# A change to a kernel

A Trainium2 kernel in Tile. Each change is traced through the code before it is run; then its result is given, and at the end why.

## The inputs

The reference program's inputs, by name, type and shape:

~~~text
L0_attn_x: float32 [4, 512, 128]
L0_attn_W_in: float32 [256, 128]
L0_attn_conv_w: float32 [128, 1, 5]
L0_attn_conv_b: float32 [128]
L0_attn_a_param: float32 [128]
L0_attn_W_out: float32 [128, 128]
L0_attn_ln_w: float32 [128]
L0_attn_ln_b: float32 [128]
L0_ffn_router_W: float32 [128, 8]
L0_ffn_router_b: float32 [8]
L0_ffn_W1: float32 [8, 128, 512]
L0_ffn_b1: float32 [8, 512]
L0_ffn_W2: float32 [8, 512, 128]
L0_ffn_b2: float32 [8, 128]
L1_attn_Wq: float32 [128, 1024]
L1_attn_Wk: float32 [128, 512]
L1_attn_Wv: float32 [128, 512]
L1_attn_Wo: float32 [1024, 128]
L1_ffn_Wqkv: float32 [6, 128, 3072]
L1_ffn_q_scale: float32 [6, 64]
L1_ffn_k_scale: float32 [6, 64]
L1_ffn_Wo: float32 [6, 1024, 128]
L1_ffn_ln_g: float32 [6, 128]
L1_ffn_ln_b: float32 [6, 128]
L1_ffn_W1: float32 [6, 128, 682]
L1_ffn_b1: float32 [6, 682]
L1_ffn_W2: float32 [6, 341, 128]
L1_ffn_b2: float32 [6, 128]
~~~

## The kernel

This version passes the check below. Parts that the changes do not touch are left out, as marked.

~~~python
from contextlib import ExitStack
import concourse.bass as bass
import concourse.tile as tile
from concourse import mybir
from concourse._compat import with_exitstack
from concourse.masks import make_identity
F32 = mybir.dt.float32
BF16 = mybir.dt.bfloat16
AF = mybir.ActivationFunctionType
ALU = mybir.AluOpType
AX = mybir.AxisListType
PSUM = bass.MemoryType.PSUM
P = 128
B, T, D = 4, 512, 128
NC = T // P
EPS = 1e-5
MASKED = -(2.0**100)
NE, DFF = 8, 512
NFC = DFF // P
NH, NKV = 8, 4
GSCALE = 128.0**-0.5
DEPTH, HEADS, DH, WIN = 6, 16, 64, 32
INNER = HEADS * DH
DI = 341
DI_CH = ((0, 128), (128, 128), (256, 85))
QB = 64
KB = WIN + QB
SW = WIN + P
QK_SCALE = 8.0
V_CONVW, V_CONVB, V_A, V_EB1 = 0, 5, 6, 7
V_LNG = V_EB1 + NE * NFC
V_LNB = V_LNG + DEPTH
V_B2 = V_LNB + DEPTH
V_B1 = V_B2 + DEPTH
NV = V_B1 + DEPTH * 6
R_LNW, R_LNB, R_RB = 0, 128, 256
R_QS = R_RB + NE
R_KS = R_QS + DEPTH * DH
NR = R_KS + DEPTH * DH
C_COS, C_SIN = 0, 512
C_ROT = 1024
C_DESC = C_ROT + 4 * NC * DH
NCONST = C_DESC + NE
M_BAND = 4 * KB
NM = 2 * M_BAND + T
@with_exitstack
def fused(ctx: ExitStack, tc: tile.TileContext, a: dict, out: bass.AP):
    nc = tc.nc
    cp = ctx.enter_context(tc.tile_pool(name="const", bufs=1))
    sm = ctx.enter_context(tc.tile_pool(name="small", bufs=4))
    xp = ctx.enter_context(tc.tile_pool(name="resid", bufs=1))
    pp = ctx.enter_context(tc.tile_pool(name="psum", bufs=2, space=PSUM))
    def psum(tag, name):
        return pp.tile([P, 2, 512] if tag == "S" else [P, 512], F32, tag=tag, name=name)
    turn = [0]
    def evac(o, i):
        turn[0] += 1
        if turn[0] % 3:
            nc.scalar.copy(o, i)
        else:
            nc.vector.tensor_copy(o, i)
    def chunks(x):
        return x.rearrange("p (c d) -> p c d", c=NC)
    vec = cp.tile([P, NV], F32, name="vec")
    row = cp.tile([P, NR], F32, name="row")
    cst = cp.tile([P, NCONST], F32, name="cst")
    ident = cp.tile([P, P], F32, name="ident")
    make_identity(nc, ident)
    ident_h = cp.tile([P, P], BF16, name="ident_h")
    nc.vector.tensor_copy(ident_h, ident)
    neg_half = cp.tile([P, 1], F32, name="neg_half")
    nc.vector.memset(neg_half, -0.5)
    mask_h = cp.tile([P, NM], BF16, name="mask_h")
    bands = [mask_h[:, i * M_BAND : (i + 1) * M_BAND] for i in range(2)]
    causal = mask_h[:, 2 * M_BAND :]
    def vcol(n, rows=P, base=0):
        return vec[base : base + rows, n : n + 1]
    xA = [xp.tile([P, NC, D], F32, name=f"xA{b}") for b in range(B)]
    def layernorm(o, i, tag):
        st = sm.tile([P, NC, 6], F32, tag="ln_st", name=f"st_{tag}")
        mv = sm.tile([P, NC, 2], F32, tag="ln_mv", name=f"mv_{tag}")
        rs = sm.tile([P, NC], F32, tag="ln_rs", name=f"rs_{tag}")
        for c in range(NC):
            nc.vector.bn_stats(st[:, c, :], i[:, c, :])
            nc.vector.bn_aggr(mv[:, c, :], st[:, c, :])
        nc.vector.tensor_scalar(rs, mv[:, :, 1], EPS, None, ALU.add)
        nc.gpsimd.tensor_tensor(rs, rs, neg_half.to_broadcast([P, NC]), ALU.pow)
        for c in range(NC):
            nc.vector.tensor_scalar(
                o[:, c, :], i[:, c, :], mv[:, c, 0:1], rs[:, c : c + 1], ALU.subtract, ALU.mult
            )
    def transposed(i, tag):
        tp = psum("tr", f"tp_{tag}")
        for c in range(NC):
            nc.tensor.transpose(tp[:, c * P : (c + 1) * P], i[:, c, :], ident)
        return tp
    lwp = ctx.enter_context(tc.tile_pool(name="w_l", bufs=2))
    before_l = ctx.enter_context(ExitStack())
    xq = before_l.enter_context(tc.tile_pool(name="resid_b", bufs=1))
    xB = [xq.tile([P, NC, D], F32, name=f"xB{b}") for b in range(B)]
    gwp = before_l.enter_context(tc.tile_pool(name="w_g", bufs=1))
    with ExitStack() as stage:
        wp = stage.enter_context(tc.tile_pool(name="w_a", bufs=1))
        wk = stage.enter_context(tc.tile_pool(name="a", bufs=2))
        win = wp.tile([P, 2 * D], F32, name="win")
        nc.sync.dma_start(win, a["win"])
        xT = wp.tile([P, B, T], F32, name="xT")
        x_in = []
        for b in range(B):
            nc.sync.dma_start(xT[:, b, :], a["xT"][:, b * T : (b + 1) * T])
            x_in.append(wp.tile([P, NC, D], F32, name=f"x_in{b}"))
            nc.scalar.dma_start(x_in[b], a["x"][b].rearrange("(c p) d -> p c d", p=P))
            if b == 0:
                nc.sync.dma_start(vec, a["vec"])
                wout = wp.tile([P, D], F32, name="wout")
                nc.scalar.dma_start(wout, a["wout"])
                nc.scalar.dma_start(row, a["row"].to_broadcast([P, NR]))
        rw = wp.tile([P, NE], F32, name="rw")
        nc.scalar.dma_start(rw, a["rw"])
        eb2 = wp.tile([NE, D], F32, name="eb2")
# ... lines 121 to 123 left out
        ew1 = [wp.tile([P, DFF], F32, name=f"ew1_{e}") for e in range(NE)]
        ew2 = [wp.tile([P, NFC, D], F32, name=f"ew2_{e}") for e in range(NE)]
# ... lines 126 to 128 left out
        gwq = gwp.tile([P, NH * D], F32, name="gwq")
        nc.sync.dma_start(gwq, a["gwq"])
        gwk = gwp.tile([P, NKV * D], F32, name="gwk")
        nc.sync.dma_start(gwk, a["gwk"])
        gwv = gwp.tile([P, NKV * D], F32, name="gwv")
        nc.sync.dma_start(gwv, a["gwv"])
        gwo = gwp.tile([P, NH, D], F32, name="gwo")
        nc.sync.dma_start(gwo, a["gwo"].rearrange("(h p) d -> p h d", p=P))
        decay = wp.tile([P, 1], F32, name="decay")
# ... lines 138 to 140 left out
        def gated_scan(b):
# ... lines 142 to 145 left out
            g = wk.tile([P, T], F32, tag="g", name=f"g{b}")
            nc.scalar.activation(g, gate, AF.Sigmoid)
            vp = wk.tile([P, T + 4], F32, tag="vp", name=f"vp{b}")
# ... lines 149 to 151 left out
            v = wk.tile([P, T], F32, tag="v", name=f"v{b}")
# ... lines 153 to 158 left out
            y = wk.tile([P, T], F32, tag="y", name=f"y{b}")
# ... lines 160 to 163 left out
        def gated_out(b, y):
# ... lines 165 to 170 left out
            r = wk.tile([P, NC, D], F32, tag="r", name=f"r{b}")
            nc.vector.tensor_tensor(r, chunks(o), x_in[b], ALU.add)
            n = wk.tile([P, NC, D], F32, tag="n", name=f"n{b}")
# ... lines 174 to 185 left out
        def each(x):
            return x[:, :, None].to_broadcast([P, NC, NE])
        def route(b):
            x1T = wk.tile([P, T], F32, tag="x1T", name=f"x1T{b}", bufs=B)
# ... lines 190 to 196 left out
            pr = wk.tile([P, NC, NE], F32, tag="pr", name=f"pr{b}", bufs=B)
            sel = sm.tile([P, NC, NE], F32, tag="sel", name=f"sel{b}")
            m = sm.tile([P, NC], F32, tag="m", name=f"m{b}")
# ... lines 200 to 217 left out
            gT = wk.tile([NE, T], F32, tag="gT", name=f"gT{b}")
# ... lines 219 to 225 left out
            acc = wk.tile([P, NC, D], F32, tag="acc", name=f"acc{b}", bufs=B)
            nc.vector.tensor_tensor(acc, chunks(bias), xA[b], ALU.add)
            return x1T, pr, acc
        def expert_in(b, e, x1T):
            hT = wk.tile([P, NFC, T], F32, tag="hT", name=f"hT{b}_{e}")
# ... lines 231 to 240 left out
            return hT
        def expert_out(b, e, hT, pr, acc):
            y = psum("S", f"y{b}_{e}")
            for c in range(NC):
# ... lines 245 to 256 left out
        todo = [(b, e) for b in range(B) for e in range(NE)]
# ... lines 258 to 266 left out
    with ExitStack() as stage:
        wk = stage.enter_context(tc.tile_pool(name="g", bufs=2))
        def rotated(w, xT, tag):
            q = psum("mm", f"rq_{tag}")
            nc.tensor.matmul(q, lhsT=w, rhs=xT, start=True, stop=True)
            t1 = wk.tile([P, T], F32, tag="t1", name=f"t1_{tag}")
            t2 = wk.tile([P, T], F32, tag="t2", name=f"t2_{tag}")
            o = wk.tile([P, T], F32, tag="rot", name=f"rot_{tag}", bufs=6)
# ... lines 275 to 283 left out
        def project(b, h):
            if h == 0:
                x2T = wk.tile([P, T], F32, tag="x2T", name=f"x2T{b}")
                evac(x2T, transposed(xB[b], f"x2_{b}"))
                V = wk.tile([P, NC, NKV * D], F32, tag="V", name=f"V{b}")
                for c in range(NC):
                    v = psum("mm", f"v{b}_{c}")
                    nc.tensor.matmul(
                        v, lhsT=x2T[:, c * P : (c + 1) * P], rhs=gwv, start=True, stop=True
                    )
                    evac(V[:, c, :], v)
                oT = wk.tile([P, NH, T], F32, tag="oT", name=f"oT{b}", bufs=1)
                batch[b] = {"x": x2T, "V": V, "o": oT}
            s = batch[b]
            kv = h // (NH // NKV)
            if h % (NH // NKV) == 0:
                s["k", kv] = rotated(gwk[:, kv * D : (kv + 1) * D], s["x"], f"k{b}_{kv}")
            s["q", h] = rotated(gwq[:, h * D : (h + 1) * D], s["x"], f"q{b}_{h}")
        def softmax(b, h):
            s = batch[b]
            qT, kT = s["q", h], s["k", h // (NH // NKV)]
            m = sm.tile([P, NC], F32, tag="m", name=f"gm{b}_{h}")
            nb = sm.tile([P, NC], F32, tag="nb", name=f"gnb{b}_{h}")
            su = sm.tile([P, NC], F32, tag="su", name=f"gsu{b}_{h}")
            pr = wk.tile([P, NC, T], F32, tag="gpr", name=f"gp{b}_{h}")
            for i2 in range(NC // 2):
                S = psum("S", f"gs{b}_{h}_{i2}")
                for i1 in range(2):
                    i = 2 * i2 + i1
                    n = (i + 1) * P
                    sc = S[:, i1, 0:n]
                    nc.tensor.matmul(
                        sc, lhsT=ident_h, rhs=causal[:, T - n :], start=True, stop=False
                    )
                    nc.tensor.matmul(
                        sc, lhsT=qT[:, i * P : n], rhs=kT[:, 0:n], start=False, stop=True
                    )
                    nc.vector.tensor_reduce(m[:, i : i + 1], sc, AX.X, ALU.max)
                    nc.vector.tensor_scalar(
                        nb[:, i : i + 1], m[:, i : i + 1], -GSCALE, None, ALU.mult
                    )
                    nc.scalar.activation(
                        pr[:, i, 0:n], sc, AF.Exp, bias=nb[:, i : i + 1], scale=GSCALE,
                        accum_out=su[:, i : i + 1],
                    )
            nc.vector.reciprocal(su, su)
            for i in range(NC):
                n = (i + 1) * P
                nc.vector.tensor_scalar(
                    pr[:, i, 0:n], pr[:, i, 0:n], su[:, i : i + 1], None, ALU.mult
                )
            s["p", h] = pr
        def weigh(b, h):
            s = batch[b]
            kv = h // (NH // NKV)
            pr = s["p", h]
            o = psum("mm", f"go{b}_{h}")
            pT = []
            for j in range(NC + 1):
                if j < NC:
                    pt = psum("tr", f"gpt{b}_{h}_{j}")
                    for i in range(j, NC):
                        nc.tensor.transpose(
                            pt[:, i * P : (i + 1) * P], pr[:, i, j * P : (j + 1) * P], ident
                        )
                    pT.append(wk.tile([P, T], F32, tag="pT", name=f"gpT{b}_{h}_{j}", bufs=4))
                    evac(pT[j][:, j * P :], pt[:, j * P :])
                if j:
                    k = j - 1
                    nc.tensor.matmul(
                        o[:, k * P :], lhsT=s["V"][:, k, kv * D : (kv + 1) * D],
                        rhs=pT[k][:, k * P :], start=k == 0, stop=k == NC - 1,
                    )
            evac(s["o"][:, h, :], o)
            if h < NH - 1:
                return
            y = psum("mm", f"gy{b}")
            for c in range(NC):
                for k in range(NH):
                    nc.tensor.matmul(
                        y[:, c * P : (c + 1) * P], lhsT=s["o"][:, k, c * P : (c + 1) * P],
                        rhs=gwo[:, k, :], start=k == 0, stop=k == NH - 1,
                    )
            r = wk.tile([P, NC, D], F32, tag="r", name=f"gr{b}")
            nc.vector.tensor_tensor(r, chunks(y), xB[b], ALU.add)
            layernorm(xA[b], r, f"g{b}")
        todo = [(b, h) for b in range(B) for h in range(NH)]
# ... lines 371 to 378 left out
    with ExitStack() as stage:
        sp = stage.enter_context(tc.tile_pool(name="l_state", bufs=1))
        wk = stage.enter_context(tc.tile_pool(name="l", bufs=2))
        sA = [sp.tile([P, T + 1], F32, name=f"sA{b}") for b in range(B)]
        HALVES = ((0, 0), (64, 1))
        def half(b, h):
            lo, off = HALVES[h]
            return sA[b][lo : lo + 64, off : off + T]
# ... lines 387 to 391 left out
        vr = [sp.tile([P, HEADS, DH + 1], F32, name=f"vr{i}") for i in range(2)]
        vk = [[sp.tile([KB, HEADS, DH + 1], F32, name=f"vk{i}_{k}") for k in range(2)] for i in range(2)]
        for v in vr:
            nc.vector.memset(v[:, :, DH : DH + 1], 1.0)
        for v in vk:
            nc.vector.memset(v[0], 0.0)
        def weights(l):
            w = {}
            w["qkv"] = lwp.tile([P, 3 * INNER], F32, tag="wqkv", name=f"wqkv{l}")
            w["o"] = lwp.tile([P, INNER // P, D], F32, tag="wo", name=f"lwo{l}")
            w["1"] = lwp.tile([P, 2 * DI], F32, tag="w1", name=f"lw1{l}")
            w["2"] = lwp.tile([P, 3, D], F32, tag="w2", name=f"lw2{l}")
            nc.sync.dma_start(w["qkv"], a["lwqkv"][l])
            nc.sync.dma_start(w["o"], a["lwo"][l].rearrange("(c p) d -> p c d", p=P))
            nc.sync.dma_start(w["1"], a["lw1"][l])
            nc.sync.dma_start(
                w["2"][:, 0:2, :], a["lw2"][l, 0:256, :].rearrange("(c p) d -> p c d", p=P)
            )
            nc.sync.dma_start(w["2"][0:85, 2, :], a["lw2"][l, 256:DI, :])
            w["rot"] = lwp.tile([P, 4, NC, DH], F32, tag="rot", name=f"rot{l}")
            for k in range(4):
                s0 = (R_QS if k < 2 else R_KS) + l * DH
                s = row[:, s0 : s0 + DH]
                src = cst[:, C_ROT + k * NC * DH : C_ROT + (k + 1) * NC * DH]
                src = src.rearrange("p (c d) -> p c d", c=NC)
                if k % 2 == 0:
                    nc.gpsimd.tensor_tensor(
                        w["rot"][:, k], src, s[:, None, :].to_broadcast([P, NC, DH]), ALU.mult
                    )
                else:
                    for to, of in ((0, 32), (32, 0)):
                        nc.gpsimd.tensor_tensor(
                            w["rot"][:, k, :, to : to + 32], src[:, :, to : to + 32],
                            s[:, None, of : of + 32].to_broadcast([P, NC, 32]), ALU.mult,
                        )
            return w
        def heads(x):
            return x.rearrange("p (h d) -> p h d", d=DH)
        def swapped(x):
            return x.rearrange("p (h two d) -> p h two d", two=2, d=32)
        class Chunk:
            def __init__(self, n, l, b, c, w, last, oT):
                self.b, self.c, self.w, self.last, self.oT = b, c, w, last, oT
                self.tag = f"{l}_{b}_{c}"
                self.cols = slice(c * P, (c + 1) * P)
                self.xs = sA[b][:, self.cols]
                self.V = vr[n % 2]
                self.VK = vk[n % 2]
                self.ss = sm.tile([P, 2 * HEADS], F32, tag="ss", name=f"ss{self.tag}")
                self.rot = {}
                self.S = {}
                self.soft = {}
                self.pT = {}
            def rotate(self, j):
                tag = f"{self.tag}_{j}"
                q = psum("mm", f"q{tag}")
                nc.tensor.matmul(
                    q, lhsT=self.xs, rhs=self.w["qkv"][:, j * 512 : (j + 1) * 512],
                    start=True, stop=True,
                )
                sq = wk.tile([P, 512], F32, tag="sq", name=f"sq{tag}")
                nc.scalar.activation(sq, q, AF.Square)
                nc.vector.tensor_reduce(
                    self.ss[:, j * 8 : j * 8 + 8], heads(sq), AX.X, ALU.add
                )
                cs = self.w["rot"][:, 2 * (j // 2), self.c, :]
                sn = self.w["rot"][:, 2 * (j // 2) + 1, self.c, :]
                t1 = wk.tile([P, 512], F32, tag="t1", name=f"lt1{tag}")
                t2 = wk.tile([P, 512], F32, tag="t2", name=f"lt2{tag}")
                nc.vector.tensor_tensor(
                    heads(t1), heads(q), cs[:, None, :].to_broadcast([P, 8, DH]), ALU.mult
                )
                sn = sn.rearrange("p (two d) -> p two d", two=2)
                nc.vector.tensor_tensor(
                    swapped(t2), swapped(q)[:, :, ::-1, :],
                    sn[:, None].to_broadcast([P, 8, 2, 32]), ALU.mult,
                )
                self.rot[j] = wk.tile([P, 512], F32, tag="rotd", name=f"ro{tag}", bufs=5)
                nc.gpsimd.tensor_tensor(self.rot[j], t1, t2, ALU.add)
            def norms(self, j, name, square):
                r = sm.tile([P, HEADS], F32, tag=name, name=f"{name}{self.tag}")
                nc.vector.tensor_scalar(
                    r, self.ss[:, j * HEADS : (j + 1) * HEADS], 1e-24, square, ALU.max, ALU.mult
                )
                nc.gpsimd.tensor_tensor(r, r, neg_half.to_broadcast([P, HEADS]), ALU.pow)
                return r
            def scale_keys(self):
                r = self.norms(1, "rk", 1.0)
                for j in range(2):
                    k = heads(self.rot[2 + j])
                    nc.gpsimd.tensor_tensor(
                        k, k, r[:, j * 8 : j * 8 + 8, None].to_broadcast([P, 8, DH]), ALU.mult
                    )
            def scale_queries(self):
                self.rq = self.norms(0, "rn", QK_SCALE**-2)
            def values(self):
                for j in range(2):
                    v = psum("mm", f"lv{self.tag}_{j}")
                    nc.tensor.matmul(
                        v, lhsT=self.xs, rhs=self.w["qkv"][:, (4 + j) * 512 : (5 + j) * 512],
                        start=True, stop=True,
                    )
                    nc.scalar.copy(self.V[:, j * 8 : j * 8 + 8, 0:DH], heads(v))
                if self.c:
                    nc.sync.dma_start(self.VK[0][0:WIN], self.last.V[P - WIN :])
                nc.sync.dma_start(self.VK[0][WIN:], self.V[0:QB])
                nc.sync.dma_start(self.VK[1], self.V[QB - WIN :])
            def turn(self):
                self.qT = wk.tile([P, HEADS // 2, P], F32, tag="qT", name=f"qT{self.tag}")
                self.kT = wk.tile([P, HEADS // 2, SW], F32, tag="kT", name=f"kT{self.tag}")
                if self.c:
                    nc.gpsimd.tensor_copy(self.kT[:, :, 0:WIN], self.last.kT[:, :, P:])
                else:
                    nc.gpsimd.memset(self.kT[:, :, 0:WIN], 0.0)
                for j in (2, 3, 0, 1):
                    tp = transposed(chunks(self.rot[j]), f"r{self.tag}_{j}")
                    if j < 2:
                        to = self.qT[:, 4 * j : 4 * j + 4, :]
                    else:
                        to = self.kT[:, 4 * j - 8 : 4 * j - 4, WIN:]
                    (nc.vector.tensor_copy if j == 2 else nc.scalar.copy)(to, chunks(tp))
            def scores(self):
                for g in range(2):
                    self.S[g] = psum("S", f"ls{self.tag}_{g}")[:, :, 0 : 4 * KB]
                    for par in range(2):
                        nc.tensor.matmul(
                            self.S[g][:, par], lhsT=ident_h, rhs=bands[min(self.c, 1)],
                            start=True, stop=False,
                        )
                for g in range(2):
                    S = self.S[g].rearrange("p a (s k) -> p a s k", s=4)
                    for s in range(4):
                        for blk in range(2):
                            for par in range(2):
                                lo, to = par * 64, blk * QB
                                nc.tensor.matmul(
                                    S[to : to + QB, par, s, :],
                                    lhsT=self.qT[lo : lo + 64, 4 * g + s, to : to + QB],
                                    rhs=self.kT[lo : lo + 64, 4 * g + s, to : to + KB],
                                    start=False, stop=s == 3,
                                )
                    self.S[g] = S
            def softmax(self, g):
                gt, S = f"{self.tag}_{g}", self.S[g]
                m = sm.tile([P, 4, 2], F32, tag="lm", name=f"lm{gt}")
                nc.vector.tensor_reduce(
                    m.rearrange("p s a -> p a s"), S, AX.X, ALU.max, negate=True
                )
                nb = sm.tile([P, 8], F32, tag="lnb", name=f"lnb{gt}")
                nc.vector.tensor_tensor(
                    nb, m.rearrange("p s a -> p (s a)"), self.rq[:, 8 * g : 8 * g + 8], ALU.mult
                )
                pr = wk.tile([P, 8, KB], F32, tag="lp", name=f"lp{gt}")
                for i in range(8):
                    nc.scalar.activation(
                        pr[:, i, :], S[:, i % 2, i // 2, :], AF.Exp,
                        bias=nb[:, i : i + 1], scale=self.rq[:, 8 * g + i : 8 * g + i + 1],
                    )
                self.soft[g] = pr
            def flip(self, g):
                pr = self.soft[g]
                pT = wk.tile([KB, 8, P], F32, tag="lpT", name=f"lpT{self.tag}_{g}")
                for k in range(2):
                    pt = psum("tr", f"lpt{self.tag}_{g}_{k}")
                    for i in range(4):
                        nc.tensor.transpose(
                            pt[0:KB, i * P : (i + 1) * P], pr[:, 4 * k + i, :], ident
                        )
                    (nc.scalar.copy if k else nc.vector.tensor_copy)(
                        pT[:, 4 * k : 4 * k + 4, :], chunks(pt[0:KB, :])
                    )
                self.pT[g] = pT
            def weigh(self, g):
                pT = self.pT[g]
                for k in range(2):
                    gt = f"{self.tag}_{g}_{k}"
                    o = psum("mm", f"lo{gt}")
                    o = o[:, 0 : 4 * (DH + 1)].rearrange("p (h d) -> p h d", h=4)
                    for i in range(4):
                        h = 8 * g + 4 * k + i
                        for blk in range(2):
                            to = blk * QB
                            nc.tensor.matmul(
                                o[to : to + QB, i, :], lhsT=pT[:, 4 * k + i, to : to + QB],
                                rhs=self.VK[blk][:, h, :], start=True, stop=True,
                            )
                    r = sm.tile([P, 4], F32, tag="lr", name=f"lr{gt}")
                    nc.vector.reciprocal(r, o[:, :, DH])
                    h0 = (8 * g + 4 * k) * DH
                    nc.vector.tensor_tensor(
                        heads(self.on[:, h0 : h0 + 256]), o[:, :, 0:DH],
                        r[:, :, None].to_broadcast([P, 4, DH]), ALU.mult,
                    )
            def finish(self):
                for j in range(2):
                    tp = transposed(chunks(self.on[:, j * 512 : (j + 1) * 512]), f"on{self.tag}_{j}")
                    nc.scalar.copy(self.oT[:, 4 * j : 4 * j + 4, self.cols], chunks(tp))
        def feedforward(l, b, w, oT):
            tag = f"{l}_{b}"
            y = psum("mm", f"ly{tag}")
            for j in range(INNER // P):
                nc.tensor.matmul(
                    y, lhsT=w["o"][:, j, :], rhs=oT[:, j, :], start=j == 0, stop=j == INNER // P - 1
                )
            for h in range(2):
                nc.vector.tensor_tensor(half(b, h), y[h * 64 : h * 64 + 64, :], half(b, h), ALU.add)
            yield
            tp = transposed(chunks(sA[b][:, 0:T]), f"f{tag}")
            n = wk.tile([P, NC, D], F32, tag="fn", name=f"fn{tag}")
            layernorm(n, chunks(tp), f"f{tag}")
            yield
            tp = transposed(n, f"fb{tag}")
            xn = wk.tile([P, T], F32, tag="xn", name=f"xn{tag}")
            nc.scalar.activation(xn, tp, AF.Identity, bias=vcol(V_LNB + l), scale=vcol(V_LNG + l))
            yield
            hT = wk.tile([P, 3, T], F32, tag="fh", name=f"fh{tag}", bufs=1)
            two = psum("S", f"fg{tag}")
            gates = [two[:, 0, :], two[:, 1, :], psum("mm", f"fg2{tag}")]
            for gate, (f0, fn) in zip(gates, DI_CH):
                nc.tensor.matmul(
                    gate[0:fn, :], lhsT=w["1"][:, DI + f0 : DI + f0 + fn], rhs=xn,
                    start=True, stop=True,
                )
            for k, (gate, (f0, fn)) in enumerate(zip(gates, DI_CH)):
                nc.scalar.activation(
                    hT[0:fn, k, :], gate[0:fn, :], AF.Gelu, bias=vcol(V_B1 + l * 6 + 3 + k, fn)
                )
            yield
            for k, (f0, fn) in enumerate(DI_CH):
                av = psum("mm", f"fa{tag}_{k}")
                nc.tensor.matmul(
                    av[0:fn, :], lhsT=w["1"][:, f0 : f0 + fn], rhs=xn, start=True, stop=True
                )
                nc.vector.scalar_tensor_tensor(
                    hT[0:fn, k, :], av[0:fn, :], vcol(V_B1 + l * 6 + k, fn), hT[0:fn, k, :],
                    ALU.add, ALU.mult,
                )
            yield
            y = psum("mm", f"fy{tag}")
            for k, (_, fn) in enumerate(DI_CH):
                nc.tensor.matmul(
                    y, lhsT=w["2"][0:fn, k, :], rhs=hT[0:fn, k, :], start=k == 0, stop=k == 2
                )
            if l == DEPTH - 1:
                xf = wk.tile([P, T], F32, tag="xn", name=f"xf{b}")
            for h in range(2):
                lo = h * 64
                nc.vector.scalar_tensor_tensor(
                    half(b, h) if l < DEPTH - 1 else xf[lo : lo + 64, :], y[lo : lo + 64, :],
                    vcol(V_B2 + l, 64, lo), half(b, h), ALU.add, ALU.add,
                )
            if l < DEPTH - 1:
                return
            yield
            tp = transposed(chunks(xf), f"xf{b}")
            nc.vector.tensor_tensor(xA[b], chunks(tp), xA[b], ALU.add)
            n = wk.tile([P, NC, D], F32, tag="fn", name=f"ln{b}")
            layernorm(n, xA[b], f"z{b}")
            nc.sync.dma_start(out[b].rearrange("(c p) d -> p c d", p=P), n)
        todo = [(l, b, c) for l in range(DEPTH) for b in range(B) for c in range(NC)]
        ws = {0: weights(0)}
        steps = []
        def advance():
            if steps:
                try:
                    next(steps[0])
                except StopIteration:
                    steps.pop(0)
        def chunk(n, last):
            l, b, c = todo[n]
            oT = last.oT if c else None
            if not c:
                oT = wk.tile([P, HEADS // 2, T], F32, tag="oT", name=f"loT{l}_{b}", bufs=1)
            return Chunk(n, l, b, c, ws[l], last, oT)
        def after(x, l):
            x.finish()
            yield
            if x.c == NC - 1:
                yield from feedforward(l, x.b, x.w, x.oT)
        def on(x):
            x.on = wk.tile([P, INNER], F32, tag="on", name=f"on{x.tag}")
        now = chunk(0, None)
        for j in (2, 3, 0, 1):
            now.rotate(j)
        now.scale_keys()
        now.scale_queries()
        now.values()
        now.turn()
        now.scores()
        for n, (l, b, c) in enumerate(todo):
            if (b, c) == (1, 0) and l + 1 < DEPTH:
                ws[l + 1] = weights(l + 1)
            nxt = chunk(n + 1, now) if n + 1 < len(todo) else None
            on(now)
            now.softmax(0)
            if nxt:
                nxt.rotate(2)
                nxt.rotate(3)
                nxt.scale_keys()
            advance()
            now.softmax(1)
            now.flip(0)
            if nxt:
                nxt.rotate(0)
            now.weigh(0)
            advance()
            now.flip(1)
            if nxt:
                nxt.rotate(1)
                nxt.scale_queries()
            now.weigh(1)
            advance()
            if nxt:
                nxt.values()
                nxt.turn()
                nxt.scores()
            advance()
            steps.append(after(now, l))
            now = nxt
        while steps:
            advance()
def _constants(np):
    f = np.float32
    c = np.zeros((P, NCONST), f)
    inv = f(1.0) / f(10000.0) ** (np.arange(0, D, 2, dtype=f) / f(D))
    fr = np.outer(np.arange(T, dtype=f), inv)
    c[:, C_COS : C_COS + T] = np.concatenate([np.cos(fr), np.cos(fr)], -1).T
    c[:, C_SIN : C_SIN + T] = np.concatenate([np.sin(fr), -np.sin(fr)], -1).T
    hd = np.arange(0, DH, 2, dtype=f)
    inv = f(1.0) / f(10000.0) ** (hd / f(DH))
    t = np.arange(T, dtype=f)
    fr = t[:, None] * inv[None, :]
    base = (hd + f(0.4 * DH)) / f(1.4 * DH)
    sc = base[None, :] ** ((t - f(T // 2)) / f(WIN // 2))[:, None]
    tables = []
    for s in (sc, f(1.0) / sc):
        cos, sin = np.cos(fr) * s, np.sin(fr) * s
        tables += [np.concatenate([cos, cos], -1), np.concatenate([-sin, sin], -1)]
    rot = np.stack(tables).astype(f).reshape(4, NC, P, DH).transpose(2, 0, 1, 3)
    c[:, C_ROT : C_ROT + 4 * NC * DH] = rot.reshape(P, -1)
    c[:, C_DESC : C_DESC + NE] = np.arange(NE, 0, -1)
    return c
def _masks(np):
    q = np.arange(P)[:, None]
    i, k = q % QB, np.arange(KB)[None, :]
    band = np.where((k < i) | (k > i + WIN), MASKED, 0.0)
    first = np.where((q < QB) & (k < WIN), MASKED, band)
    k = np.arange(-(T - P), P)[None, :]
    causal = np.where(q < k, MASKED, 0.0)
    m = np.concatenate([np.tile(first, (1, 4)), np.tile(band, (1, 4)), causal], 1)
    return m.astype(mybir.dt.np(BF16))
def _layout(np, i):
    def per_feature(v):
        return np.ascontiguousarray(np.asarray(v).reshape(-1, P).T)
    b1 = np.zeros((DEPTH, 2, 3 * P), np.float32)
    b1[:, :, :DI] = np.asarray(i["L1_ffn_b1"]).reshape(DEPTH, 2, DI)
    vec = [
        np.asarray(i["L0_attn_conv_w"]).reshape(D, 5),
# ... lines 750 to 782 left out
def kernel(**inputs):
# ... lines 784 to 788 left out
    for name, v in _layout(np, inputs).items():
        arrays[f"in_{name}_dram"] = v
        aps[name] = nc.dram_tensor(
            f"in_{name}_dram", v.shape, mybir.dt.from_np(v.dtype), kind="ExternalInput"
        ).ap()
    out = nc.dram_tensor("out_0_dram", (B, T, D), F32, kind="ExternalOutput").ap()
# ... lines 795 to 799 left out
~~~

## The check

Each version is built for the chip and then run in the instruction-level simulator with its race detector on. The run must end, and the outputs must be finite and agree with the reference within bounds. A version can fail by a data race, a semaphore race, a deadlock, NaN or inf, wrong values, a read of memory that it has not written, or a refusal by the build. The simulator fills memory that was never written with NaN and refuses most reads of bytes that still belong to an earlier tile. Tile gives a tile its slot at its first write; tiles of one tag take their slots in the order in which the code first writes them, while other ready work may be reordered; a deadlock over slots is found when the kernel is built.

## Change 1, to the kernel above

~~~diff
--- before.py
+++ after.py
@@ -429,19 +429,22 @@
             return x.rearrange("p (h d) -> p h d", d=DH)
         def swapped(x):
             return x.rearrange("p (h two d) -> p h two d", two=2, d=32)
+        def move(engine, o, i):
+            (nc.vector.tensor_copy if engine is nc.vector else nc.scalar.copy)(o, i)
         class Chunk:
-            def __init__(self, n, l, b, c, w, last, oT):
-                self.b, self.c, self.w, self.last, self.oT = b, c, w, last, oT
+            def __init__(self, n, l, b, c, w, last):
+                self.l, self.b, self.c, self.w, self.last = l, b, c, w, last
                 self.tag = f"{l}_{b}_{c}"
-                self.cols = slice(c * P, (c + 1) * P)
-                self.xs = sA[b][:, self.cols]
+                self.xs = sA[b][:, c * P : (c + 1) * P]
                 self.V = vr[n % 2]
                 self.VK = vk[n % 2]
                 self.ss = sm.tile([P, 2 * HEADS], F32, tag="ss", name=f"ss{self.tag}")
                 self.rot = {}
                 self.S = {}
-                self.soft = {}
+                self.nb = {}
+                self.P = {}
                 self.pT = {}
+                self.on = {}
             def rotate(self, j):
                 tag = f"{self.tag}_{j}"
                 q = psum("mm", f"q{tag}")
@@ -449,11 +452,6 @@
                     q, lhsT=self.xs, rhs=self.w["qkv"][:, j * 512 : (j + 1) * 512],
                     start=True, stop=True,
                 )
-                sq = wk.tile([P, 512], F32, tag="sq", name=f"sq{tag}")
-                nc.scalar.activation(sq, q, AF.Square)
-                nc.vector.tensor_reduce(
-                    self.ss[:, j * 8 : j * 8 + 8], heads(sq), AX.X, ALU.add
-                )
                 cs = self.w["rot"][:, 2 * (j // 2), self.c, :]
                 sn = self.w["rot"][:, 2 * (j // 2) + 1, self.c, :]
                 t1 = wk.tile([P, 512], F32, tag="t1", name=f"lt1{tag}")
@@ -466,8 +464,13 @@
                     swapped(t2), swapped(q)[:, :, ::-1, :],
                     sn[:, None].to_broadcast([P, 8, 2, 32]), ALU.mult,
                 )
-                self.rot[j] = wk.tile([P, 512], F32, tag="rotd", name=f"ro{tag}", bufs=5)
+                self.rot[j] = wk.tile([P, 512], F32, tag="rotd", name=f"ro{tag}", bufs=6)
                 nc.gpsimd.tensor_tensor(self.rot[j], t1, t2, ALU.add)
+                sq = wk.tile([P, 512], F32, tag="sq", name=f"sq{tag}")
+                nc.scalar.activation(sq, q, AF.Square)
+                nc.vector.tensor_reduce(
+                    self.ss[:, j * 8 : j * 8 + 8], heads(sq), AX.X, ALU.add
+                )
             def norms(self, j, name, square):
                 r = sm.tile([P, HEADS], F32, tag=name, name=f"{name}{self.tag}")
                 nc.vector.tensor_scalar(
@@ -484,55 +487,50 @@
                     )
             def scale_queries(self):
                 self.rq = self.norms(0, "rn", QK_SCALE**-2)
-            def values(self):
-                for j in range(2):
-                    v = psum("mm", f"lv{self.tag}_{j}")
-                    nc.tensor.matmul(
-                        v, lhsT=self.xs, rhs=self.w["qkv"][:, (4 + j) * 512 : (5 + j) * 512],
-                        start=True, stop=True,
-                    )
-                    nc.scalar.copy(self.V[:, j * 8 : j * 8 + 8, 0:DH], heads(v))
+            def values(self, j):
+                v = psum("mm", f"lv{self.tag}_{j}")
+                nc.tensor.matmul(
+                    v, lhsT=self.xs, rhs=self.w["qkv"][:, (4 + j) * 512 : (5 + j) * 512],
+                    start=True, stop=True,
+                )
+                nc.scalar.copy(self.V[:, j * 8 : j * 8 + 8, 0:DH], heads(v))
+            def spread(self):
                 if self.c:
                     nc.sync.dma_start(self.VK[0][0:WIN], self.last.V[P - WIN :])
                 nc.sync.dma_start(self.VK[0][WIN:], self.V[0:QB])
                 nc.sync.dma_start(self.VK[1], self.V[QB - WIN :])
-            def turn(self):
+            def window(self):
                 self.qT = wk.tile([P, HEADS // 2, P], F32, tag="qT", name=f"qT{self.tag}")
                 self.kT = wk.tile([P, HEADS // 2, SW], F32, tag="kT", name=f"kT{self.tag}")
                 if self.c:
                     nc.gpsimd.tensor_copy(self.kT[:, :, 0:WIN], self.last.kT[:, :, P:])
                 else:
                     nc.gpsimd.memset(self.kT[:, :, 0:WIN], 0.0)
-                for j in (2, 3, 0, 1):
-                    tp = transposed(chunks(self.rot[j]), f"r{self.tag}_{j}")
-                    if j < 2:
-                        to = self.qT[:, 4 * j : 4 * j + 4, :]
-                    else:
-                        to = self.kT[:, 4 * j - 8 : 4 * j - 4, WIN:]
-                    (nc.vector.tensor_copy if j == 2 else nc.scalar.copy)(to, chunks(tp))
-            def scores(self):
-                for g in range(2):
-                    self.S[g] = psum("S", f"ls{self.tag}_{g}")[:, :, 0 : 4 * KB]
-                    for par in range(2):
-                        nc.tensor.matmul(
-                            self.S[g][:, par], lhsT=ident_h, rhs=bands[min(self.c, 1)],
-                            start=True, stop=False,
-                        )
-                for g in range(2):
-                    S = self.S[g].rearrange("p a (s k) -> p a s k", s=4)
-                    for s in range(4):
-                        for blk in range(2):
-                            for par in range(2):
-                                lo, to = par * 64, blk * QB
-                                nc.tensor.matmul(
-                                    S[to : to + QB, par, s, :],
-                                    lhsT=self.qT[lo : lo + 64, 4 * g + s, to : to + QB],
-                                    rhs=self.kT[lo : lo + 64, 4 * g + s, to : to + KB],
-                                    start=False, stop=s == 3,
-                                )
-                    self.S[g] = S
-            def softmax(self, g):
-                gt, S = f"{self.tag}_{g}", self.S[g]
+            def turn(self, j, engine):
+                tp = transposed(chunks(self.rot[j]), f"r{self.tag}_{j}")
+                if j < 2:
+                    to = self.qT[:, 4 * j : 4 * j + 4, :]
+                else:
+                    to = self.kT[:, 4 * j - 8 : 4 * j - 4, WIN:]
+                move(engine, to, chunks(tp))
+            def scores(self, g):
+                gt = f"{self.tag}_{g}"
+                S = psum("S", f"ls{gt}")[:, :, 0 : 4 * KB]
+                for par in range(2):
+                    nc.tensor.matmul(
+                        S[:, par], lhsT=ident_h, rhs=bands[min(self.c, 1)], start=True, stop=False
+                    )
+                S = S.rearrange("p a (s k) -> p a s k", s=4)
+                for s in range(4):
+                    for blk in range(2):
+                        for par in range(2):
+                            lo, to = par * 64, blk * QB
+                            nc.tensor.matmul(
+                                S[to : to + QB, par, s, :],
+                                lhsT=self.qT[lo : lo + 64, 4 * g + s, to : to + QB],
+                                rhs=self.kT[lo : lo + 64, 4 * g + s, to : to + KB],
+                                start=False, stop=s == 3,
+                            )
                 m = sm.tile([P, 4, 2], F32, tag="lm", name=f"lm{gt}")
                 nc.vector.tensor_reduce(
                     m.rearrange("p s a -> p a s"), S, AX.X, ALU.max, negate=True
@@ -541,67 +539,66 @@
                 nc.vector.tensor_tensor(
                     nb, m.rearrange("p s a -> p (s a)"), self.rq[:, 8 * g : 8 * g + 8], ALU.mult
                 )
-                pr = wk.tile([P, 8, KB], F32, tag="lp", name=f"lp{gt}")
+                self.S[g], self.nb[g] = S, nb
+                self.P[g] = wk.tile([P, 8, KB], F32, tag="lp", name=f"lp{gt}")
+            def exponentials(self, g, of):
+                for i in of:
+                    nc.scalar.activation(
+                        self.P[g][:, i, :], self.S[g][:, i % 2, i // 2, :], AF.Exp,
+                        bias=self.nb[g][:, i : i + 1],
+                        scale=self.rq[:, 8 * g + i : 8 * g + i + 1],
+                    )
+            def flip(self, g, k, engine):
+                if k == 0:
+                    self.pT[g] = wk.tile([KB, 8, P], F32, tag="lpT", name=f"lpT{self.tag}_{g}")
+                pt = psum("tr", f"lpt{self.tag}_{g}_{k}")
+                for i in range(4):
+                    nc.tensor.transpose(
+                        pt[0:KB, i * P : (i + 1) * P], self.P[g][:, 4 * k + i, :], ident
+                    )
+                move(engine, self.pT[g][:, 4 * k : 4 * k + 4, :], chunks(pt[0:KB, :]))
+            def weigh(self, g):
+                gt = f"{self.tag}_{g}"
+                o = psum("S", f"lo{gt}")[:, :, 0 : 4 * (DH + 1)]
+                o = o.rearrange("p a (h d) -> p a h d", h=4)
                 for i in range(8):
-                    nc.scalar.activation(
-                        pr[:, i, :], S[:, i % 2, i // 2, :], AF.Exp,
-                        bias=nb[:, i : i + 1], scale=self.rq[:, 8 * g + i : 8 * g + i + 1],
-                    )
-                self.soft[g] = pr
-            def flip(self, g):
-                pr = self.soft[g]
-                pT = wk.tile([KB, 8, P], F32, tag="lpT", name=f"lpT{self.tag}_{g}")
-                for k in range(2):
-                    pt = psum("tr", f"lpt{self.tag}_{g}_{k}")
-                    for i in range(4):
-                        nc.tensor.transpose(
-                            pt[0:KB, i * P : (i + 1) * P], pr[:, 4 * k + i, :], ident
+                    for blk in range(2):
+                        to = blk * QB
+                        nc.tensor.matmul(
+                            o[to : to + QB, i // 4, i % 4, :],
+                            lhsT=self.pT[g][:, i, to : to + QB],
+                            rhs=self.VK[blk][:, 8 * g + i, :], start=True, stop=True,
                         )
-                    (nc.scalar.copy if k else nc.vector.tensor_copy)(
-                        pT[:, 4 * k : 4 * k + 4, :], chunks(pt[0:KB, :])
-                    )
-                self.pT[g] = pT
-            def weigh(self, g):
-                pT = self.pT[g]
-                for k in range(2):
-                    gt = f"{self.tag}_{g}_{k}"
-                    o = psum("mm", f"lo{gt}")
-                    o = o[:, 0 : 4 * (DH + 1)].rearrange("p (h d) -> p h d", h=4)
-                    for i in range(4):
-                        h = 8 * g + 4 * k + i
-                        for blk in range(2):
-                            to = blk * QB
-                            nc.tensor.matmul(
-                                o[to : to + QB, i, :], lhsT=pT[:, 4 * k + i, to : to + QB],
-                                rhs=self.VK[blk][:, h, :], start=True, stop=True,
-                            )
-                    r = sm.tile([P, 4], F32, tag="lr", name=f"lr{gt}")
-                    nc.vector.reciprocal(r, o[:, :, DH])
-                    h0 = (8 * g + 4 * k) * DH
-                    nc.vector.tensor_tensor(
-                        heads(self.on[:, h0 : h0 + 256]), o[:, :, 0:DH],
-                        r[:, :, None].to_broadcast([P, 4, DH]), ALU.mult,
-                    )
-            def finish(self):
-                for j in range(2):
-                    tp = transposed(chunks(self.on[:, j * 512 : (j + 1) * 512]), f"on{self.tag}_{j}")
-                    nc.scalar.copy(self.oT[:, 4 * j : 4 * j + 4, self.cols], chunks(tp))
-        def feedforward(l, b, w, oT):
+                r = sm.tile([P, 2, 4], F32, tag="lr", name=f"lr{gt}")
+                nc.vector.reciprocal(r, o[:, :, :, DH])
+                self.on[g] = wk.tile([P, 512], F32, tag="on", name=f"on{gt}", bufs=4)
+                nc.vector.tensor_tensor(
+                    self.on[g].rearrange("p (a h d) -> p a h d", a=2, h=4), o[:, :, :, 0:DH],
+                    r[:, :, :, None].to_broadcast([P, 2, 4, DH]), ALU.mult,
+                )
+            def lift(self, j):
+                if j == 0:
+                    self.oT = wk.tile([P, HEADS // 2, P], F32, tag="oT", name=f"oT{self.tag}")
+                tp = transposed(chunks(self.on[j]), f"on{self.tag}_{j}")
+                nc.scalar.copy(self.oT[:, 4 * j : 4 * j + 4, :], chunks(tp))
+            def project(self):
+                y = psum("mm", f"ly{self.tag}")[:, 0:P]
+                for j in range(INNER // P):
+                    nc.tensor.matmul(
+                        y, lhsT=self.w["o"][:, j, :], rhs=self.oT[:, j, :],
+                        start=j == 0, stop=j == INNER // P - 1,
+                    )
+                for h in range(2):
+                    to = half(self.b, h)[:, self.c * P : (self.c + 1) * P]
+                    nc.vector.tensor_tensor(to, y[h * 64 : h * 64 + 64, :], to, ALU.add)
+        def feedforward(l, b, w):
             tag = f"{l}_{b}"
-            y = psum("mm", f"ly{tag}")
-            for j in range(INNER // P):
-                nc.tensor.matmul(
-                    y, lhsT=w["o"][:, j, :], rhs=oT[:, j, :], start=j == 0, stop=j == INNER // P - 1
-                )
-            for h in range(2):
-                nc.vector.tensor_tensor(half(b, h), y[h * 64 : h * 64 + 64, :], half(b, h), ALU.add)
-            yield
             tp = transposed(chunks(sA[b][:, 0:T]), f"f{tag}")
-            n = wk.tile([P, NC, D], F32, tag="fn", name=f"fn{tag}")
+            n = wk.tile([P, NC, D], F32, tag="fn", name=f"fn{tag}", bufs=1)
             layernorm(n, chunks(tp), f"f{tag}")
             yield
             tp = transposed(n, f"fb{tag}")
-            xn = wk.tile([P, T], F32, tag="xn", name=f"xn{tag}")
+            xn = wk.tile([P, T], F32, tag="xn", name=f"xn{tag}", bufs=1)
             nc.scalar.activation(xn, tp, AF.Identity, bias=vcol(V_LNB + l), scale=vcol(V_LNG + l))
             yield
             hT = wk.tile([P, 3, T], F32, tag="fh", name=f"fh{tag}", bufs=1)
@@ -626,14 +623,14 @@
                     hT[0:fn, k, :], av[0:fn, :], vcol(V_B1 + l * 6 + k, fn), hT[0:fn, k, :],
                     ALU.add, ALU.mult,
                 )
-            yield
+                yield
             y = psum("mm", f"fy{tag}")
             for k, (_, fn) in enumerate(DI_CH):
                 nc.tensor.matmul(
                     y, lhsT=w["2"][0:fn, k, :], rhs=hT[0:fn, k, :], start=k == 0, stop=k == 2
                 )
             if l == DEPTH - 1:
-                xf = wk.tile([P, T], F32, tag="xn", name=f"xf{b}")
+                xf = wk.tile([P, T], F32, tag="xn", name=f"xf{b}", bufs=1)
             for h in range(2):
                 lo = h * 64
                 nc.vector.scalar_tensor_tensor(
@@ -645,11 +642,14 @@
             yield
             tp = transposed(chunks(xf), f"xf{b}")
             nc.vector.tensor_tensor(xA[b], chunks(tp), xA[b], ALU.add)
-            n = wk.tile([P, NC, D], F32, tag="fn", name=f"ln{b}")
+            n = wk.tile([P, NC, D], F32, tag="fn", name=f"ln{b}", bufs=1)
             layernorm(n, xA[b], f"z{b}")
             nc.sync.dma_start(out[b].rearrange("(c p) d -> p c d", p=P), n)
         todo = [(l, b, c) for l in range(DEPTH) for b in range(B) for c in range(NC)]
         ws = {0: weights(0)}
+        traced = nc.cur_bb.bb.instructions
+        first = len(traced)
+        made = []
         steps = []
         def advance():
             if steps:
@@ -657,59 +657,86 @@
                     next(steps[0])
                 except StopIteration:
                     steps.pop(0)
-        def chunk(n, last):
-            l, b, c = todo[n]
-            oT = last.oT if c else None
-            if not c:
-                oT = wk.tile([P, HEADS // 2, T], F32, tag="oT", name=f"loT{l}_{b}", bufs=1)
-            return Chunk(n, l, b, c, ws[l], last, oT)
-        def after(x, l):
-            x.finish()
-            yield
-            if x.c == NC - 1:
-                yield from feedforward(l, x.b, x.w, x.oT)
-        def on(x):
-            x.on = wk.tile([P, INNER], F32, tag="on", name=f"on{x.tag}")
-        now = chunk(0, None)
-        for j in (2, 3, 0, 1):
-            now.rotate(j)
-        now.scale_keys()
-        now.scale_queries()
-        now.values()
-        now.turn()
-        now.scores()
-        for n, (l, b, c) in enumerate(todo):
-            if (b, c) == (1, 0) and l + 1 < DEPTH:
-                ws[l + 1] = weights(l + 1)
-            nxt = chunk(n + 1, now) if n + 1 < len(todo) else None
-            on(now)
-            now.softmax(0)
-            if nxt:
-                nxt.rotate(2)
-                nxt.rotate(3)
-                nxt.scale_keys()
-            advance()
-            now.softmax(1)
-            now.flip(0)
-            if nxt:
-                nxt.rotate(0)
-            now.weigh(0)
-            advance()
-            now.flip(1)
-            if nxt:
-                nxt.rotate(1)
-                nxt.scale_queries()
-            now.weigh(1)
-            advance()
-            if nxt:
-                nxt.values()
-                nxt.turn()
-                nxt.scores()
-            advance()
-            steps.append(after(now, l))
-            now = nxt
+        def at(i):
+            return made[i] if 0 <= i < len(made) else None
+        for i in range(len(todo) + 4):
+            if i < len(todo):
+                l, b, c = todo[i]
+                if (b, c) == (1, 0) and l + 1 < DEPTH:
+                    ws[l + 1] = weights(l + 1)
+                made.append(Chunk(i, l, b, c, ws[l], at(i - 1)))
+            xa, xb, xc, xd, xe = (at(i - k) for k in (4, 3, 2, 1, 0))
+            k = (i - 4) % NC
+            if xd:
+                xd.window()
+            if xc:
+                xc.flip(0, 0, nc.vector)
+            if xe:
+                xe.rotate(2)
+            if xc:
+                xc.flip(0, 1, nc.scalar)
+            if xa:
+                xa.project()
+                if xa.c == NC - 1:
+                    steps.append(feedforward(xa.l, xa.b, xa.w))
+                k = (xa.c + 1) % NC
+            if xd:
+                xd.turn(2, nc.scalar)
+            if xe:
+                xe.rotate(3)
+                xe.scale_keys()
+            if xd:
+                xd.turn(0, nc.scalar)
+            if xc:
+                xc.weigh(0)
+            if xb:
+                xb.lift(0)
+            if xd:
+                xd.scores(0)
+            if xe:
+                xe.rotate(0)
+            if xd:
+                xd.exponentials(0, range(8))
+            if xc:
+                xc.flip(1, 0, nc.vector)
+            if k in (0, 2):
+                advance()
+            if xc:
+                xc.flip(1, 1, nc.vector)
+            if k in (1, 2, 3):
+                advance()
+            if xd:
+                xd.turn(3, nc.scalar)
+            if xe:
+                xe.rotate(1)
+                xe.scale_queries()
+            if xd:
+                xd.turn(1, nc.scalar)
+            if xc:
+                xc.weigh(1)
+            if xb:
+                xb.lift(1)
+            if xd:
+                xd.scores(1)
+            if xe:
+                xe.values(0)
+            if xd:
+                xd.exponentials(1, range(4))
+            if k in (0, 2):
+                advance()
+            if xe:
+                xe.values(1)
+                xe.spread()
+            if xd:
+                xd.exponentials(1, range(4, 8))
         while steps:
             advance()
+        order = mybir.DependencyInfo(mybir.DependencyClass.NoSync, mybir.DependencyReason.DATA)
+        last = {}
+        for ins in traced[first:]:
+            if ins.engine in last:
+                tc.add_manual_dep(ins, last[ins.engine].name, order, reason="the order written")
+            last[ins.engine] = ins
 def _constants(np):
     f = np.float32
     c = np.zeros((P, NCONST), f)
~~~

### Trace

1. Hunks, in order.
 - `move` helper: picks a VectorE or ScalarE copy.
 - `Chunk.__init__`: drops `oT`, `cols` and `soft`; adds `nb`, `P` and `on` dictionaries. `V` and `VK` remain `vr[n % 2]` and `vk[n % 2]`.
 - `rotate`: the square and its sum move behind the rotation; tag "rotd" gets 6 slots.
 - `values(j)` and `spread` split the old `values`; `window` and `turn(j, engine)` split the old `turn`.
 - `scores(g)`: one "S" tile, the maximum and `nb`; `exponentials(g, of)` writes "lp".
 - `flip(g, k, engine)`: "tr" to "lpT". `weigh(g)`: output in "S" instead of "mm"; "on" has 4 slots of [P, 512].
 - `lift` and `project`: per-chunk "oT", "mm" `y`, residual added per chunk into `sA`.
 - `feedforward`: no output projection; "fn" and "xn" with 1 slot; a yield inside the `av` loop.
 - Main loop: five chunks in flight, and at the end a `NoSync` chain over all traced instructions of each engine. The `weights(l + 1)` trigger stays at `(b, c) == (1, 0)`.

2. Stage distances. In trip i, `xe` is chunk i, `xd` is i-1, `xc` is i-2, `xb` is i-3 and `xa` is i-4. Trips run from 0 to 99 for 96 chunks. In trip 0 only `xe` exists; trip 1 adds `xd`, trip 4 `xa`. In trip 99 only `xa` = chunk 95 is left. `at` returns None outside the list, so no index goes astray.

3. Does `project` overwrite `sA` columns that a later chunk still needs? For h = 1 it writes partitions 64 to 127, columns c*128+1 to c*128+128, one column into the next chunk. Chunk 0 projects in trip 4. Chunk 3 of that batch takes all its `xs` reads in trip 3, ending with `values(1)`. The `xe` of trip 4 belongs to the next batch. No old value is lost.

4. Are the two `V`/`VK` sets enough? Chunk i's `spread` writes `vk[i % 2]` at the end of trip i. Chunk i-2 reads that set in `weigh(0)` and `weigh(1)`, both earlier in trip i. `last.V` is `vr[(i-1) % 2]`, rewritten only in trip i+1. The rows `VK[0][0:WIN]` for c = 0 keep zeros or an older chunk's finite rows, and the `first` mask makes their weights zero. This holds.

5. Rotating tags. "rotd": chunk i's rotations come in the order 2, 3, 0, 1, and six slots serve 4 of the previous chunk and 2 new ones. `rotate(0)` needs the previous `rot[2]`, freed by `turn(2)` above it; `rotate(1)` needs the previous `rot[0]`, freed by `turn(0)` above it. "lp": `exponentials(0, ...)` follows both `flip(0, ...)`, and `exponentials(1, ...)` follows both `flip(1, ...)`. "on": 4 slots, at most 3 live when `weigh(0)` writes. "kT": `window` in trip i takes the slot of chunk i-3, last read in trip i-1's `window`. All close.

6. PSUM. "S" is 2 slots of 2 banks, "mm" 2 and "tr" 2, so 8 banks. `weigh` writes 4*65 = 260 columns in each of two banks, below 512. Its matmuls each start and stop, so no partial sum in the bank depends on bits that a neighbour's start flag clears; the Trainium skill's PSUM page says that flag clears bits, not data. `scores(0)` needs `self.rq` and `qT`, `kT` slices 0 to 3, written by `turn(2)` and `turn(0)` above it.

7. Feed-forward pace. One batch needs 7 `next` calls: norm; `xn`; gates; three `av` pieces; the last `y` and return. With k = 0, 1, 2, 3 the `advance` calls number 2, 1, 3, 1, which is 7 per four trips. Batch (0, 0) is appended in trip 7 (chunk 3 as `xa`) and ends in trip 10; layer 1 reads it from trip 16. The data order between layers is right. The last layer needs 8 calls and the closing `while steps` drains it.

8. Is the weights trigger still late enough for two slots per tag? `ws[l + 1] = weights(l + 1)` for l = 1 is traced at the start of trip 20, before everything else of that trip. "w2" then needs the slot of `lw20`, as `lwp` has `bufs=2`. Who reads `lw20` last? Batch (0, 3): its chunk 15 is `xa` in trip 19, where the feed-forward is appended and gets 2 calls (norm, `xn`). Trip 20 (k = 1) gives the gates; trip 21 (k = 2) the three `av` pieces; trip 22 (`xa` = chunk 18, c = 2, k = 3) the seventh call with `lhsT=w["2"][0:fn, k, :]`. So the write of `lw22` is traced two trips ahead of the last reader of the tile whose slot it needs. Before the change the same trigger came after that reader: the generator took four calls per chunk from chunk 16 on and ended by chunk 17.

9. Could other work simply pass the waiting load? Without a chain the scheduler could do so, since the tile takes its slot only at its first write. The added loop forbids it: `tc.add_manual_dep(ins, last[ins.engine].name, order, ...)` ties each traced instruction to its predecessor on its engine. `first` was taken after `weights(0)`, so both the `weights(2)` loads and everything in trips 20 to 22 are in the chain.

10. Follow the SP queue. Trip 20 has, in order: `nc.sync.dma_start(w["qkv"], ...)`, "wo", "w1", the two "w2" loads, and at the trip's end `xe.spread()` of chunk 20. "wqkv" and "wo" of layer 0 are finished by trips 15 and 19. "w1" waits for the `av` matmuls of trip 21. Those need only `spread` of chunk 19 or older ahead of them, so that one alone would move on. "w2" waits for the matmuls of the seventh call in trip 22.

11. Follow the PE queue in trip 22. There `xc` is chunk 20. `xc.weigh(0)` reads `rhs=self.VK[blk][:, 8 * g + i, :]`, written by `spread` of chunk 20. It stands above `if k in (1, 2, 3): advance()`, the only call k = 3 makes. So PE order puts `weigh(0)` before the `lw20` matmuls. The circle: `lw22` load waits for the slot; the slot waits for the `y` matmuls of `feedforward(0, 3)`; they come after `weigh(0)` of chunk 20 on PE; that waits for `spread(20)`; and it comes after the `lw22` load on SP.

12. Could a spare slot open the circle? `lw21` holds the other slot and is read by layer 1, whose first feed-forward is appended in trip 23. No. `weights(1)` in trip 4 has a free second slot, so the first case is l = 1. l = 2 to 4 would repeat it.

13. Remaining places: "fn" with one slot is read by the transposes in the next call; `xf` reuses "xn" after its last `av` read. Large buffers shrink ("oT" 16 KiB to 8 KiB per partition, "fn" and "xn" halved), so space is not in doubt. `project` adds a PSUM and an SBUF input on matching 64-row halves. No fault there.

14. Weighing: the data flow and the rotating tiles look sound, but the chain in steps 8 to 12 is circular on every schedule that respects it. The forecast is a deadlock over the "w2" slot, expected when the kernel is built. The residual doubt is whether the edges bind DMA issues on SP as the code reads.

Verdict before the run: it deadlocks (chance of passing: 8 in 100).

### Result

The version deadlocked.

~~~text
DeadlockException: Deadlock detected!
Tile lw22_9234 (needed by I-9238, InstDMACopy from kernel.py::407) is waiting for a slot of tag 'w2' of pool 'w_l' (bufs=2); all of that tag's slots are held by lw20_4425, lw21_5110.
If the tiles on a line above must be live at the same time, raise bufs= for their tag or give some of them another tag.
  line 822, in kernel: with tile.TileContext(nc) as tc:
~~~

## Trying a fix

Steps 8 to 12 found this: lw22_9234 waits at line 407 for a w2 slot while lw20_4425 and lw21_5110 hold both. A repair must trace the loads behind trip 22, where lw20 is last read, yet before trip 32; the trigger at (2, 0) falls in trip 24.

~~~diff
--- before.py
+++ after.py
@@ -663,5 +663,5 @@
             if i < len(todo):
                 l, b, c = todo[i]
-                if (b, c) == (1, 0) and l + 1 < DEPTH:
+                if (b, c) == (2, 0) and l + 1 < DEPTH:
                     ws[l + 1] = weights(l + 1)
                 made.append(Chunk(i, l, b, c, ws[l], at(i - 1)))
~~~

The loads of layer l+1 are now traced in trip 16l+8, after the last feed-forward read of layer l-1 in trip 16l+6 and before the first rotation in trip 16l+16. All w_l tags then follow written order, with no added space. Counting the other rotating tags and the S, mm and tr slots shows no second circle. The residual risk is a value error that the deadlock hid. Chance of passing: 88 in 100.

The patched version passed the check.

The pass confirms that loads traced in trip 16l+8, two trips after the last read of the old "w2" tile, build and run with the chain in place. It does not test the chain or any other hunk alone, and the patched version was not run on a chip. The demand before the patch that the loads stand behind trip 22 is stricter than needed. Traced anywhere behind `spread` of chunk 20, the "w2" load would no longer hold up the work that the reader of `lw20` needs; such a version was not run. The patch cures the fault for the check. It gives up four of the twelve trips between the loads and their layer's first use.

## Why change 1 failed

The deciding rule is in the code and the tool's behaviour: `lwp` has two slots per tag, and once each engine's order is fixed, a tile's first write must not stand on its queue ahead of work that the last reader of the tile whose slot it takes needs first. Tracing the write behind that reader is the sure way to keep this. Before the change the same trigger and slots were safe, because that reader was traced by chunk 17, ahead of chunk 20, and no chain existed.

On a chip. The build stops while the instructions are being ordered, so no program exists and nothing reaches a chip.

The trace in hindsight. Steps 8 to 12 decided it, and they hold. Step 8 set the trip of the load against the trip of the old tile's last reader, steps 9 to 11 closed the circle through the chain, and step 12 showed that no slot was spare. The doubt in step 14, whether the edges bind DMA issues on the sync queue, is settled only as far as the outcome agrees, since the message does not print the circle. The repeats for l = 2 to 4 were never reached in the failing version. The pass of the patched version, which changes only the trigger, supports the closings in steps 3 to 7 and 13 within the check. The deciding steps rest on no left-out lines.

To carry over. When a change delays the readers of a rotating tile by pipelining and also fixes each engine's order, recount the trip of the old tile's last reader against the trip that first writes the tile taking its slot. Then look for work behind that write on its queue which the reader's engine needs first.
